# A change to a kernel

A Trainium2 kernel in raw Bass. Each change is traced through the code before it is run; then its result is given, and at the end why.

## The inputs

The reference program's inputs, by name, type and shape:

~~~text
x: float32 [16, 64, 256]
ctx_768: float32 [16, 1024, 192]
L0_xattn_Wq: float32 [256, 256]
L0_xattn_bq: float32 [256]
L0_xattn_Wk: float32 [256, 192]
L0_xattn_bk: float32 [256]
L0_xattn_Wv: float32 [256, 192]
L0_xattn_bv: float32 [256]
L0_attn_w_qkv: float32 [256, 768]
L0_attn_ln_w: float32 [256]
L0_attn_w_proj: float32 [256, 256]
L0_ffn_gate_w: float32 [8, 256]
L0_ffn_w1: float32 [8, 256, 704]
L0_ffn_w2: float32 [8, 704, 256]
L0_ffn_w3: float32 [8, 256, 704]
L0_ffn_sw1: float32 [256, 384]
L0_ffn_sw2: float32 [384, 256]
L0_ffn_sw3: float32 [256, 384]
L1_xattn_Wq: float32 [256, 256]
L1_xattn_bq: float32 [256]
L1_xattn_Wkv: float32 [512, 192]
L1_xattn_bkv: float32 [512]
L1_xattn_Wo: float32 [256, 256]
L1_xattn_bo: float32 [256]
L1_attn_attention_mask: int32 [4, 512]
L1_attn_ln_attn_g: float32 [256]
L1_attn_ln_attn_b: float32 [256]
L1_attn_Wq: float32 [256, 256]
L1_attn_bq: float32 [256]
L1_attn_Wk: float32 [256, 256]
L1_attn_bk: float32 [256]
L1_attn_Wv: float32 [256, 256]
L1_attn_bv: float32 [256]
L1_attn_ln_conv_g: float32 [256]
L1_attn_ln_conv_b: float32 [256]
L1_attn_conv_w: float32 [256, 64, 4]
L1_attn_conv_b: float32 [256]
L1_attn_ln_boom_g: float32 [256]
L1_attn_ln_boom_b: float32 [256]
L1_attn_Wb: float32 [1024, 256]
L1_attn_bb: float32 [1024]
L1_attn_Wu: float32 [256, 1024]
L1_attn_bu: float32 [256]
L1_ffn_router_W: float32 [256, 8]
L1_ffn_router_b: float32 [8]
L1_ffn_W1: float32 [8, 256, 1024]
L1_ffn_b1: float32 [8, 1024]
L1_ffn_W2: float32 [8, 1024, 256]
L1_ffn_b2: float32 [8, 256]
L2_xattn_Wq: float32 [256, 512]
L2_xattn_Wk: float32 [192, 512]
L2_xattn_Wv: float32 [192, 512]
L2_xattn_Wo: float32 [512, 256]
L2_xattn_bo: float32 [256]
L2_attn_theta_log: float32 [128]
L2_attn_nu_log: float32 [128]
L2_attn_gamma_log: float32 [128]
L2_attn_B_re: float32 [128, 256]
L2_attn_B_im: float32 [128, 256]
L2_attn_C_re: float32 [256, 128]
L2_attn_C_im: float32 [256, 128]
L2_attn_D: float32 [256]
L2_ffn_Wg: float32 [256, 8]
L2_ffn_bg: float32 [8]
L2_ffn_W1: float32 [8, 256, 1024]
L2_ffn_W2: float32 [8, 256, 1024]
L2_ffn_W3: float32 [8, 1024, 256]
L3_xattn_Wq: float32 [256, 512]
L3_xattn_Wk: float32 [192, 512]
L3_xattn_Wv: float32 [192, 512]
L3_xattn_Wo: float32 [512, 256]
L3_xattn_bo: float32 [256]
L3_attn_in_proj_w: float32 [256, 1024]
L3_attn_conv_w: float32 [512, 1, 3]
L3_attn_conv_b: float32 [512]
L3_attn_x_proj_w: float32 [512, 544]
L3_attn_dt_proj_w: float32 [512, 512]
L3_attn_dt_proj_b: float32 [512]
L3_attn_out_proj_w: float32 [512, 256]
L3_attn_A_log: float32 [512, 16]
L3_attn_D_param: float32 [512]
L3_ffn_k0: bool [512, 1024]
L3_ffn_k1: bool [1024, 1024]
L3_ffn_k2: bool [1024, 256]
L3_ffn_s0: float32 []
L3_ffn_s1: float32 []
L3_ffn_s2: float32 []
~~~

## The kernel

This version passes the check below. Parts that the changes do not touch are left out, as marked.

~~~python
import concourse.bass as bass
from concourse import mybir
from contextlib import ExitStack
F32 = mybir.dt.float32
F32R = mybir.dt.float32r
U8 = mybir.dt.uint8
I32 = mybir.dt.int32
ALU = mybir.AluOpType
ACT = mybir.ActivationFunctionType
AX = mybir.AxisListType
P = 128
B, S, D = 16, 64, 256
# ... lines 13 to 15 left out
SK, CC = 1024, 192
C1 = CC - P
KT = SK // P
HALF = 512
HT = NT // 2
# ... lines 21 to 23 left out
class Chip:
    SEMS = 36
    def __init__(self, nc):
# ... lines 27 to 46 left out
        self.keys_in = [nc.alloc_semaphore(f"keys_in_{n}") for n in range(4)]
        self.context_in = [nc.alloc_semaphore(f"context_in_{n}") for n in range(4)]
# ... lines 49 to 63 left out
class Stage:
    def __init__(self, chip):
        self.chip, self.nc = chip, chip.nc
# ... lines 67 to 76 left out
    def sbuf(self, *shape, dtype=F32):
        self.chip.names = n = self.chip.names + 1
        return self.stack.enter_context(self.nc.sbuf_tensor(f"buf{n}", list(shape), dtype))
    def psum(self, *shape):
        self.chip.names = n = self.chip.names + 1
        return self.stack.enter_context(self.nc.psum_tensor(f"acc{n}", list(shape), F32))
    def sems(self, n):
        return [self.mine.pop() for _ in range(n)]
# ... lines 85 to 94 left out
    def __init__(self, eng, sem, base=0):
        self.eng, self.sem, self.base, self.n = eng, sem, base, 0
# ... lines 97 to 101 left out
    def __init__(self, chip, st, src, twice=False, ahead=False):
        self.src, self.twice, self.n, self.ahead = src, twice, chip.norm, ahead
# ... lines 104 to 142 left out
        self.chip, self.statistics, self.keep, self.tiles = chip, statistics, keep, tiles
        self.links = 0
        self.rooted, self.inverted, self.normed, self.turned = st.sems(4)
        chip.normed_tiles = tiles
# ... lines 147 to 185 left out
class FirstHalf:
    def __init__(self, chip, st, statistics, keep, dst, banks):
        self.chip, self.statistics, self.keep, self.dst, self.banks = chip, statistics, keep, dst, banks
        self.scaled, self.by_act, self.by_dve, self.turned = st.sems(4)
        chip.normed_tiles = HT
# ... lines 191 to 197 left out
    def on_vector(self, dve, measure):
        n, src = self.chip.norm, self.statistics.src
# ... lines 200 to 208 left out
    def on_scalar(self, act):
        n, src = self.chip.norm, self.statistics.src
# ... lines 211 to 234 left out
        self.chip, self.landed = chip, landed
    def one_tile(self, dve, c, X, j):
        chip, n = self.chip, self.chip.norm
# ... lines 238 to 269 left out
        self.loads = [(self.x_part[:, :, :], w["L3_attn_x_proj_wT"]), (self.dt[:, :, :], w["L3_attn_dt_proj_w"])]
        self.filled, self.copied, self.kept = chip.step_filled, chip.step_copied, chip.step_kept
# ... lines 272 to 289 left out
    for _ in range(n):
# ... lines 291 to 307 left out
def normed_jobs(chip, src, keep, dst, ident, jobs, loads=(), gain=None, twice=False, sets=(), setup=None, early=None,
                at=None, then=None, nbanks=4, also=None, stats=None, own=None, each_half=None, rest_at=None, ahead=None, both=False):
    nc = chip.nc
    n = chip.norm
    first, chip.normed_tiles = chip.normed_tiles, 0
    late, chip.late = chip.late, None
# ... lines 314 to 346 left out
        for _, _, _, on, _ in jobs:
# ... lines 348 to 492 left out
def matmul_jobs(chip, jobs, loads, setup=None, nbanks=6, then=None, stats=None, twice=False, ahead=(), also=None, first=None,
                between=None):
    nc = chip.nc
    with Stage(chip) as st:
# ... lines 497 to 501 left out
        for _, _, on, _ in jobs:
# ... lines 503 to 533 left out
        def _(act):
            for dst, src in loads[1::2]:
                act.dma_start(dst, src).then_inc(loaded, 16)
            if loads:
                act.wait_ge(loaded, 16 * len(loads))
# ... lines 539 to 549 left out
        def _(dve):
            if loads:
                dve.wait_ge(loaded, 16 * len(loads))
# ... lines 553 to 576 left out
def copy_out(dst):
    def write(eng, acc):
        return eng.copy(dst, acc) if is_scalar_engine(eng) else eng.tensor_copy(dst, acc)
    return write
def is_scalar_engine(eng):
    return eng.engine == mybir.EngineType.Activation
def halves(h):
    return slice(h * HALF, (h + 1) * HALF)
# ... lines 585 to 589 left out
        self.chip = chip
# ... lines 591 to 594 left out
        self.loads = [(self.par[:, n:n + 1], w["L2_attn_" + x]) for n, x in enumerate(("theta_log", "nu_log", "gamma_log"))
                      ] + [(self.restart[:, :], w["L2_attn_restart"].partition_broadcast(P))]
# ... lines 597 to 599 left out
        chip, par = self.chip, self.par
# ... lines 601 to 611 left out
        for part in (6.28125, 0.0019350051879882812, 3.0199e-07):
# ... lines 613 to 645 left out
def lru(chip, X, xn, xnT, ident, w, front, ahead):
# ... lines 647 to 649 left out
    with ExitStack() as es:
# ... lines 651 to 655 left out
        part, drive = [sb(P, HALF) for _ in range(4)], [sb(P, HALF) for _ in range(2)]
# ... lines 657 to 661 left out
        def recurrence(st, turned, banks, features, act_steps, statistics, next_norm):
            driven, steps, turned_back, read_out, added = st.sems(5)
            out = [turned[n % 2][n // 2] for n in range(4)]
            def on_pe(pe):
# ... lines 666 to 675 left out
                for j in range(NT):
                    if j % 4 == 0:
                        pe.wait_ge(turned_back, j // 4 + 1)
                    if j >= 4:
                        pe.wait_ge(added, j - 3)
# ... lines 681 to 686 left out
                pe.wait_ge(added, 5)
            def on_dve(dve):
# ... lines 689 to 714 left out
                for j in range(NT):
                    dve.wait_ge(read_out, j + 1)
                    dve.tensor_tensor(X[:, j, :], X[:, j, :], out[j % 4][:, 0:D], ALU.add).then_inc(added, 1)
                    dve.wait_ge(added, j + 1)
# ... lines 719 to 725 left out
        normed_jobs(chip, X, xn, xnT, ident, [],
                    loads=[(Cre[:, :], w["C_re"]), (Cim[:, :], w["C_im"]), (Dd[:, :, :], w["D"])],
# ... lines 728 to 744 left out
        chip.names = n = chip.names + 1
# ... lines 746 to 752 left out
def binary_mlp(chip, X, xn, xnT, ident, w, front, ahead):
# ... lines 754 to 756 left out
    with ExitStack() as es:
# ... lines 758 to 767 left out
        def mlp(st, turned, banks, features, act_steps, statistics, next_norm):
            (scaled, x_split, filled, evicted, rounded, split_by_dve, split_by_pool, bits_by_act, bits_by_dve,
             finished, stored) = st.sems(11)
# ... lines 771 to 879 left out
        normed_jobs(chip, X, xn, x_upper, ident, [],
                    loads=[(sc[:, n:n + 1], w[f"s{n}"].partition_broadcast(P)) for n in range(3)],
# ... lines 882 to 886 left out
def conv_pool_mlp(chip, X, xn, xnT, ident, w, front, ahead):
# ... lines 888 to 891 left out
    with ExitStack() as es:
# ... lines 893 to 898 left out
        with ExitStack() as inner:
# ... lines 900 to 906 left out
            def convolved(st, turned, banks, features, act_steps, statistics, next_norm):
                biased, filled, summed = st.sems(3)
# ... lines 909 to 932 left out
            normed_jobs(chip, X, H, lambda c, h: hp[:, c, h * 8:h * 8 + 8, PAD:], ident, [],
                        loads=[(W[:, n, :, :], w["W" + x]) for n, x in enumerate("qkv")] +
# ... lines 935 to 938 left out
        def pooled(st, turned, banks, features, act_steps, statistics, next_norm):
# ... lines 940 to 943 left out
            projected, evicted, queries_pooled, keyed, keys_pooled, valued, added = st.sems(7)
# ... lines 945 to 981 left out
            def on_dve(dve):
# ... lines 983 to 1000 left out
                def by_values(j):
# ... lines 1002 to 1004 left out
                    if j >= 2:
                        dve.wait_ge(added, j - 1)
# ... lines 1007 to 1009 left out
                    dve.tensor_tensor(H[:, j, :], H[:, j, :], t_sb[j % 2][:, :], ALU.add).then_inc(added, 1)
                    dve.wait_ge(added, j + 1)
# ... lines 1012 to 1027 left out
        normed_jobs(chip, H, xn, aT, ident, [], gain=gains[:, 1], stats=H, ahead=xn, own=pooled,
                    then={"act": lambda act, done: work["act"](act)})
# ... lines 1030 to 1039 left out
        normed_jobs(chip, H, xn, aT, ident, jobs, gain=gains[:, 2], rest_at=2, own=add_bias)
# ... lines 1041 to 1049 left out
        matmul_jobs(chip, jobs, [], stats=X, ahead=ahead)
E = 8
def peeled(eng, n, first=1, last=0):
# ... lines 1053 to 1059 left out
def gate_products(chip, X, xn, xnT, ident, gate, gate_bias, logits, loads):
    jobs = []
    for j in range(NT):
        def write(eng, acc, j=j):
# ... lines 1064 to 1067 left out
    normed_jobs(chip, X, xn, xnT, ident, jobs, loads=loads, both=True, then={"dve": lambda dve, done: chip.wait_far(dve)})
class Choice:
# ... lines 1070 to 1074 left out
        self.hit, self.rest, self.ex, self.place = (sb(P, NT, E) for _ in range(4))
        self.part, self.top, self.best = sb(P, K, NT, E), sb(P, NT), sb(P, NT)
    def choose(self, c, dve, descending):
        wide = [P, NT, E]
        for k in range(self.K):
            left = self.logits[:, :, :]
            if k:
                c.link(dve.scalar_tensor_tensor(out=self.rest[:, :, :], in0=self.picks[:, 0, :, :], scalar=-3.0e38,
                                                in1=left, op0=ALU.mult, op1=ALU.add))
                left = self.rest[:, :, :]
# ... lines 1085 to 1110 left out
    def rows(self, c, dve, row):
        wide = [P, self.K, NT, E]
        c.link(dve.tensor_tensor(self.part[:, :, :, :], self.picks[:, :, :, :],
                                 self.place[:, :, :].unsqueeze(1).broadcast_to(wide), ALU.mult))
        c.link(dve.tensor_reduce(row[:, :, :].rearrange("p k j -> p (k j)"),
                                 self.part[:, :, :, :].rearrange("p k j e -> p (k j) e"), AX.X, ALU.add))
    def shift(self, dve):
        return dve.tensor_tensor(self.rest[:, :, :], self.logits[:, :, :],
                                 self.top[:, :].unsqueeze(2).broadcast_to([P, NT, E]), ALU.subtract)
    def exponent(self, act):
        return act.activation(self.ex[:, :, :], self.rest[:, :, :], ACT.Exp)
    def weigh(self, c, dve, scale, over_all):
        K = self.K
        wide = [P, K, NT, E]
        c.link(dve.tensor_tensor(self.part[:, :, :, :], self.picks[:, :, :, :],
                                 self.ex[:, :, :].unsqueeze(1).broadcast_to(wide), ALU.mult))
        c.link(dve.tensor_reduce(scale[:, :, :].rearrange("p k j -> p (k j)"),
                                 self.part[:, :, :, :].rearrange("p k j e -> p (k j) e"), AX.X, ALU.add))
# ... lines 1129 to 1142 left out
def routed_experts(chip, X, xn, xnT, ident, logits, K, tables, width, gated, loads_of, ahead, shared=None, step=None):
# ... lines 1144 to 1149 left out
    RING = 4
    with ExitStack() as es:
# ... lines 1152 to 1184 left out
        with Stage(chip) as st:
# ... lines 1186 to 1201 left out
            up_in, down_in, row_in, written = st.sems(2), st.sems(2), st.sems(2), st.sems(2)
            steps, ranked, numbered, placed, tabled, shifted, exp_done = st.sems(7)
# ... lines 1204 to 1207 left out
            (padded, turned, taken_ready, up_filled, silu_done, hid_ready, down_filled, given_ready,
             rest_filled, rest_done, first_added, added, earlier_written, all_written) = st.sems(14)
# ... lines 1210 to 1233 left out
            def _(sync):
# ... lines 1235 to 1241 left out
                def weights(n, i, x):
# ... lines 1243 to 1245 left out
                    for dst, src in to_up:
                        sync.dma_start(dst, src).then_inc(up_in[x], 16)
                    if bias:
                        wait_past(sync, hid_ready, (n - 1) * M)
                        for dst, src in to_bias:
                            sync.dma_start(dst, src).then_inc(chip.up_bias_in[x], 16)
                    wait_past(sync, given_ready if bias else down_filled, n - 1)
                    for dst, src in to_down:
                        sync.dma_start(dst, src).then_inc(down_in[x], 16)
# ... lines 1255 to 1279 left out
                if step:
                    sync.wait_ge(step.kept, 4 * 16)
# ... lines 1282 to 1302 left out
            def _(pe):
# ... lines 1304 to 1381 left out
                pe.wait_ge(added, 2)
# ... lines 1383 to 1437 left out
            def _(dve):
# ... lines 1439 to 1502 left out
                def measure(j):
                    dve.wait_ge(*landed(j))
                    dve.scalar_tensor_tensor(out=X[:, j, :], in0=back[:, j, :], scalar=scale[:, 0, j:j + 1],
                                             in1=X[:, j, :], op0=ALU.mult, op1=ALU.add).then_inc(added, 1)
                    dve.wait_ge(added, j + 1)
# ... lines 1508 to 1548 left out
        routed_experts(chip, X, xn, xnT, ident, logits, 1, tables, 1024, False, loads_of, ahead, step=chip.step_parts)
# ... lines 1550 to 1555 left out
        self.chip, self.w = chip, w
# ... lines 1557 to 1563 left out
def capacity_experts(chip, X, xn, xnT, ident, w, front, ahead):
# ... lines 1565 to 1571 left out
    RING = 4
    with ExitStack() as es:
# ... lines 1574 to 1601 left out
        with Stage(chip) as st:
# ... lines 1603 to 1615 left out
            up_in, down_in, row_in, written, written_early = (st.sems(2) for _ in range(5))
            scattered, gathered = chip.slots_scattered, chip.slots_gathered
            (turned, taken_ready, up_filled, silu_done, hid_ready, down_filled, out_ready, turned_back, given_ready,
             added, steps, ranked, numbered, placed, found, shifted, exp_done) = st.sems(17)
# ... lines 1620 to 1674 left out
            def _(pe):
# ... lines 1676 to 1740 left out
                pe.wait_ge(added, NT + 2)
# ... lines 1742 to 1776 left out
            def _(dve):
# ... lines 1778 to 1783 left out
                def add_early():
                    for j in range(NT):
                        if j % 4 == 0:
                            dve.wait_ge(chip.slots_gathered_early[j // 4], 64)
                        dve.scalar_tensor_tensor(out=X[:, j, :], in0=back_early[:, j, :], scalar=scale[:, 1, j:j + 1],
                                                 in1=X[:, j, :], op0=ALU.mult, op1=ALU.add).then_inc(added, 1)
                def measure(j):
                    dve.wait_ge(*landed(j))
                    dve.wait_ge(added, NT + j)
                    dve.scalar_tensor_tensor(out=X[:, j, :], in0=back[:, j, :], scalar=scale[:, 0, j:j + 1],
                                             in1=X[:, j, :], op0=ALU.mult, op1=ALU.add).then_inc(added, 1)
                    dve.wait_ge(added, NT + j + 1)
# ... lines 1796 to 1826 left out
                        dve.wait_ge(silu_done, n + 1)
                        dve.tensor_tensor(hid[:, m, :], sil[:, n % RING, :], acc_up[n % RING][:, 1, 0:CAP], ALU.mult
                                          ).then_inc(hid_ready, 1)
                        if e and m == 2:
                            give_out(e - 1)
                give_out(E - 1)
                add_early()
                next_norm.on_vector(dve, measure)
def one_head_xattn_front(chip, w):
    Wq, bq = front_views(chip, (DC, D), (DC,))
    return (Wq, bq), [(Wq[:, :, :], w["Wq"]), (bq, w["bq"])]
# ... lines 1838 to 1843 stand in the diff
        ct0, ct1 = [[sb(P, SK) for _ in range(2)] for _ in range(RING)], [[sb(P, HALF) for _ in range(2)] for _ in range(RING)]
        q0, q1, of_bias = sb(P, T), sb(P, T), sb(P, PAIRS)
        weights = QueryWeights(chip, sb, front)
        out0, out1 = sb(P, D), sb(C1 + 1, D)
        def load_keys(sync, p):
            for x in range(2):
                b, r = 2 * p + x, p % RING
                sync.dma_start(ct0[r][x][:, :], w["ctxT"][b, 0:P]).then_inc(chip.keys_in[r], 16)
                for h in range(2):
                    sync.dma_start(ct1[r][x][h * C1:h * C1 + C1, :], w["ctxT"][b, P:CC, halves(h)]
                                   ).then_inc(chip.keys_in[r], 16)
        def load_context(sync, p):
            for x in range(2):
                sync.dma_start(ctx[p % RING][x][:, :, :], w["ctx"][2 * p + x]).then_inc(chip.context_in[p % RING], 16)
        def load_first(sync):
            chip.load_far(sync, [(out0[:, :], w["Wv"][0:P]), (out1[0:C1, :], w["Wv"][P:CC]), (out1[C1:C1 + 1, :], w["bv"])])
        def load_pairs(*pairs):
            def load(sync):
                for p in pairs:
                    load_keys(sync, p)
# ... lines 1864 to 1883 left out
                        then={"dve": lambda dve, done: chip.wait_far(dve)})
        with Stage(chip) as st:
            probs = [st.sbuf(P, SK) for _ in range(2)]
            probsT = [st.sbuf(P, KT, P) for _ in range(2)]
            mixed = st.sbuf(P, CC)
            m0, m1 = st.sbuf(P, P), st.sbuf(C1 + 1, P)
            negmax, shift, total, inverse = (st.sbuf(P, PAIRS) for _ in range(4))
            acc_s = [st.psum(P, SK) for _ in range(2)]
            acc_t = st.psum(P, KT, P)
            acc_m = st.psum(P, HALF)
# ... lines 1894 to 1900 stand in the diff
            block = st.block()
            @block.sync
            def _(sync):
# ... lines 1904 to 1920 stand in the diff
                        for x in range(2):
                            b, to = 2 * p + x, slice(x * S, x * S + S)
                            pe.matmul(s[to, halves(h)], q0[:, b * S:b * S + S], ct0[r][x][:, halves(h)],
                                      start=True, stop=False)
                    for h in range(2):
                        for x in range(2):
                            b, to, at = 2 * p + x, slice(x * S, x * S + S), slice(h * C1, h * C1 + C1)
                            ins = pe.matmul(s[to, halves(h)], q1[at, b * S:b * S + S], ct1[r][x][at, :],
                                            start=False, stop=True)
                    ins.then_inc(scored, 1)
                def turn_mixed(p):
                    pe.wait_ge(mixed_ready, p + 1)
                    pe.transpose(acc_m0, mixed[:, 0:P], ident[:, :])
                    pe.transpose(acc_m1, mixed[:, P:CC], ident[:, :]).then_inc(mixed_turned, 1)
                def turn(p):
                    pe.wait_ge(exp_done, p + 1)
                    if p:
                        pe.wait_ge(turned_copied, p)
                    for k in range(KT):
                        ins = pe.transpose(acc_t[:, k, :], probs[p % 2][:, tile(k)], ident[:, :])
                    ins.then_inc(turned, 1)
                def output(p):
                    pe.wait_ge(mixed_copied, p + 1)
                    if p == 0:
                        pe.wait_ge(ones_ready, 1)
                    if p:
                        pe.wait_ge(added, p)
                    pe.matmul(acc_y[:, 0:D], m0[:, :], out0[:, :], start=True, stop=False)
                    pe.matmul(acc_y[:, 0:D], m1[:, :], out1[:, :], start=False, stop=True).then_inc(y_filled, 1)
                def mix(p):
                    r = p % RING
                    pe.wait_ge(chip.context_in[r], 32 * (p // RING) + 32)
                    pe.wait_ge(turned_copied, p + 1)
                    if p:
                        pe.wait_ge(mixed_copied, p)
                    for k in range(KT):
                        for x in range(2):
                            to = slice(x * S, x * S + S)
                            ins = pe.matmul(acc_o[to, :], probsT[p % 2][:, k, to], ctx[r][x][:, k, :],
# ... lines 1960 to 1965 left out
                        pe.wait_ge(exp_done, PAIRS - 1)
                        next_norm.turn(pe, lambda c, j: first_features[:, c, tile(j)])
                    if i >= 3:
                        turn_mixed(i - 3)
                    if 1 <= i <= PAIRS:
                        turn(i - 1)
                    if i >= 3:
                        output(i - 3)
                    if 2 <= i <= PAIRS + 1:
                        mix(i - 2)
                idle_products(chip, pe, acc_s[1], 4)
# ... lines 1977 to 1982 stand in the diff
            def _(act):
                chip.phases.sines(act)
                def exponent(p):
                    act.wait_ge(shift_ready, p + 1)
                    if p >= 2:
                        act.wait_ge(turned, p - 1)
                    act.activation(probs[p % 2][:, :], acc_s[p % 2][:, :], ACT.Exp, bias=shift[:, p:p + 1],
                                   accum_out=total[:, p:p + 1]).then_inc(exp_done, 1)
                def keep_mixed(p):
                    act.wait_ge(mixed_turned, p + 1)
                    if p:
                        act.wait_ge(y_filled, p)
# ... lines 1995 to 2000 stand in the diff
                        exponent(i)
                next_norm.copy(act, lambda c: first_features[:, c, :], xnT)
                next_norm.wait_normed(act)
                statistics.root(act)
            @block.vector
            def _(dve):
                def largest(p):
                    v = slice(p, p + 1)
                    dve.wait_ge(scored, p + 1)
                    dve.tensor_reduce(negmax[:, v], acc_s[p % 2][:, :], AX.X, ALU.max, negate=True).then_inc(max_ready, 1)
                    dve.wait_ge(max_ready, p + 1)
                    dve.scalar_tensor_tensor(out=shift[:, v], in0=negmax[:, v], scalar=of_bias[:, v], in1=of_bias[:, v],
                                             op0=ALU.subtract, op1=ALU.add).then_inc(shift_ready, 1)
                def keep(p):
# ... lines 2015 to 2017 left out
                    dve.tensor_copy(probsT[p % 2][:, :, :], acc_t[:, :, :]).then_inc(turned_copied, 1)
                def scale(p):
                    v = slice(p, p + 1)
                    dve.reciprocal(inverse[:, v], total[:, v]).then_inc(inverse_ready, 1)
                    dve.wait_ge(inverse_ready, p + 1)
                    dve.wait_ge(mixed_filled, p + 1)
                    if p:
                        dve.wait_ge(mixed_turned, p)
                    dve.tensor_scalar(mixed[:, :], acc_o, inverse[:, v], None, ALU.mult).then_inc(mixed_ready, 1)
                def add(p):
                    dve.wait_ge(y_filled, p + 1)
                    dve.tensor_tensor(X[:, p, :], X[:, p, :], acc_y[:, 0:D], ALU.add).then_inc(added, 1)
                    dve.wait_ge(added, p + 1)
# ... lines 2031 to 2036 stand in the diff
                        keep(i - 1)
                    if i >= 3:
                        add(i - 3)
                    if 2 <= i <= PAIRS + 1:
                        dve.wait_ge(exp_done, i - 1)
                        scale(i - 2)
                statistics.close(dve)
class QueryWeights:
    def __init__(self, chip, sb, front):
        self.chip = chip
# ... lines 2047 to 2050 left out
    def loads(self, w):
# ... lines 2052 to 2079 left out
def load_tokens(chip, X, ident, w, load_first, load_later, weights):
    with Stage(chip) as st:
        spread, filled, phases_in = st.sems(3)
        acc_whole, acc_rest = st.psum(P, DC, 2 * P), st.psum(P, HALF)
        acc_row, acc_bias = acc_rest[:, 0:D], acc_rest[:, D:D + DC + 1]
        zeroed, eps_set, ident_in = st.sems(3)
        x_in = st.sems(4)
# ... lines 2087 to 2102 left out
        def _(act):
            for to, source in chip.phases.loads:
                act.dma_start(to, source).then_inc(phases_in, 16)
            act.wait_ge(phases_in, 16 * len(chip.phases.loads))
# ... lines 2107 to 2119 left out
        def _(sync):
# ... lines 2121 to 2124 left out
            for to, source in chip.first_loads + weights.loads(w):
# ... lines 2126 to 2131 left out
def attend_eight(chip, X, xn, xnT, q0, q1, Wv0, Wv1, Wo, bias, first, w, ident, ahead):
# ... lines 2133 to 2137 left out
    with Stage(chip) as st:
        ct0, ct1, ctx = [first[0], st.sbuf(P, SK)], [first[1], st.sbuf(P, HALF)], [first[2], st.sbuf(P, KT, CC)]
# ... lines 2140 to 2151 left out
        keys_in, ctx_in = st.sems(2), st.sems(2)
        (scored, part_most, most_ready, most_turned, top_ready, top_spread, spread_copied, shifted, exp_done, adding,
         partial_ready, summed, inverse_ready, mixed, mixed_copied, values_filled, values_ready, y_filled, added,
         biased, ones_ready) = st.sems(21)
# ... lines 2156 to 2162 left out
        def _(sync):
            st.clear_other_set(sync)
            chip.load_far(sync, ahead)
            for b in range(1, B):
                x = b % 2
                if b >= 2:
                    sync.wait_ge(scored, 4 * b - 4)
                sync.dma_start(ct0[x][:, :], w["ctxT"][b, 0:P]).then_inc(keys_in[x], 16)
                for h in range(2):
                    sync.dma_start(ct1[x][h * C1:h * C1 + C1, :], w["ctxT"][b, P:CC, halves(h)]
                                   ).then_inc(keys_in[x], 16)
                if b >= 2:
                    sync.wait_ge(mixed, 2 * b - 2)
                sync.dma_start(ctx[x][:, :, :], w["ctx"][b]).then_inc(ctx_in[x], 16)
# ... lines 2177 to 2200 left out
        def _(pe):
            def scores(p):
# ... lines 2203 to 2205 left out
                elif y == 0:
                    pe.wait_ge(keys_in[x], 48 * ((b - 1) // 2) + 48)
                for n in range(KT):
                    if p and n % 4 == 0:
                        pe.wait_ge(shifted, 2 * p - 1 + n // 4)
                    pe.matmul(acc_s[:, n, :], ct0[x][:, tile(key_tile(n))], q0[:, b, 4 * y:4 * y + 4, :],
                              start=(n % 2 == 0), stop=False)
                for n in range(2):
                    for i in range(2):
                        for h in range(2):
                            at, k = slice(h * C1, h * C1 + C1), 2 * n + i
                            ins = pe.matmul(acc_s[:, 4 * n + 2 * h + i, :], ct1[x][at, tile(k)],
                                            q1[at, b, 4 * y:4 * y + 4, :], start=False, stop=(i == 1))
                    ins.then_inc(scored, 1)
# ... lines 2220 to 2231 left out
            def mix_wide(p, following):
# ... lines 2233 to 2237 left out
                if p:
                    pe.wait_ge(mixed_copied, p)
                for n in range(KT):
# ... lines 2241 to 2246 left out
                    pe.matmul(acc_m[:, 0:ROWS], ctx[x][:, key_tile(n), 0:P], probsT[y][:, n, :], start=(n == 0),
                              stop=(n == KT - 1))
            def mix_rest(p):
                x, y = p // 2 % 2, p % 2
                for n in range(KT):
                    for s in range(2):
                        ins = pe.matmul(acc_m[s * C1:s * C1 + C1, 2 * P:3 * P], ctx[x][:, key_tile(n), P:CC],
# ... lines 2254 to 2268 left out
            def project_values(g):
                pe.wait_ge(mixed_copied, 4 * g + 4)
                if g:
                    pe.wait_ge(added, g)
                for i in range(HEADS // 2):
                    for s in range(2):
                        pe.matmul(acc_v[s * C1:s * C1 + C1, i, :], Wv0[:, i, s * C1:s * C1 + C1],
# ... lines 2276 to 2280 left out
            def project_out(g):
# ... lines 2282 to 2284 left out
                ins.then_inc(y_filled, 1)
# ... lines 2286 to 2311 left out
        def _(act):
# ... lines 2313 to 2321 left out
            def keep(p):
# ... lines 2323 to 2328 left out
                act.copy(m1[g % 2][:, 2 * e:2 * e + 2, at:at + S],
                         acc_m[:, 2 * P:3 * P].rearrange("p (h s) -> p h s", s=S)).then_inc(mixed_copied, 1)
# ... lines 2331 to 2344 left out
        def _(dve):
            def find_most(p):
                for n in range(2):
                    dve.wait_ge(scored, 2 * p + n + 1)
# ... lines 2349 to 2371 left out
            def add(g):
                if g == 0:
                    dve.wait_ge(biased, 1)
                dve.wait_ge(y_filled, g + 1)
                dve.tensor_tensor(X[:, g, :], X[:, g, :], acc_y, ALU.add).then_inc(added, 1)
                dve.wait_ge(added, g + 1)
# ... lines 2378 to 2394 left out
def eight_head_xattn(chip, X, xn, xnT, ident, w, Wq, ahead):
# ... lines 2396 to 2398 left out
    with ExitStack() as es:
# ... lines 2400 to 2402 left out
        ct0, ct1, ctx = sb(P, SK), sb(P, HALF), sb(P, KT, CC)
        def first_batch(sync):
            sync.dma_start(ct0[:, :], w["ctxT"][0, 0:P]).then_inc(chip.first_keys_in, 16)
            for h in range(2):
                sync.dma_start(ct1[h * C1:h * C1 + C1, :], w["ctxT"][0, P:CC, halves(h)]).then_inc(chip.first_keys_in, 16)
            sync.dma_start(ctx[:, :, :], w["ctx"][0]).then_inc(chip.first_context_in, 16)
            chip.first_keys += 3
            chip.first_contexts += 1
        with ExitStack() as inner:
# ... lines 2412 to 2423 left out
            normed_jobs(chip, X, xn, xnT, ident, jobs,
                        loads=[(WkT[:, :, :], w["WkT"]), (Wv0[:, :, :], w["Wv0"]), (Wv1[:, :, :], w["Wv1"]),
# ... lines 2426 to 2428 left out
            for i in range(MC):
                for t, qd in enumerate((q0, q1)):
                    for h in range(2):
                        for e in range(2):
                            at = slice(e * DH, e * DH + DH)
                            def write(eng, acc, qd=qd, n=2 * i + e, h=h):
                                dst = qd[:, 8 * h:8 * h + 8, n, :]
                                src = acc.rearrange("p (b s) -> p b s", s=S)
                                return eng.copy(dst, src) if is_scalar_engine(eng) else eng.tensor_copy(dst, src)
# ... lines 2438 to 2440 left out
        attend_eight(chip, X, xn, xnT, q0, q1, Wv0, Wv1, Wo, bias, (ct0, ct1, ctx), w, ident, ahead)
# ... lines 2442 to 2444 left out
def sixteen_head_xattn(chip, X, xn, xnT, ident, w, front, ahead):
# ... lines 2446 to 2450 left out
    UNITS = 4
    HT = KT // 2
    with ExitStack() as es:
# ... lines 2454 to 2460 left out
        def first_batch(sync):
            sync.dma_start(first_ct0[:, :], w["ctxT"][0, 0:P]).then_inc(chip.first_keys_in, 16)
            for g in range(2):
                sync.dma_start(first_ct1[g * C1:g * C1 + C1, :], w["ctxT"][0, P:CC]).then_inc(chip.first_keys_in, 16)
# ... lines 2465 to 2469 left out
        for h in range(2):
            for m in range(DC):
                def write(eng, acc, m=m, h=h):
                    src = acc.rearrange("p (b s) -> p b s", s=S)
                    for t in range(2):
                        dst = a[:, 8 * h:8 * h + 8, m, t, :]
                        if is_scalar_engine(eng):
                            ins = eng.activation(dst, src, ACT.Identity, bias=shift[:, m, t:t + 1], scale=side[:, t:t + 1])
                        else:
                            ins = eng.tensor_scalar(dst, src, bq[:, m:m + 1], side[:, t:t + 1], ALU.add, ALU.mult)
# ... lines 2480 to 2482 left out
        normed_jobs(chip, X, xn, xnT, ident, jobs,
                    loads=[(Wk0[:, :], w["Wk"][0:P]), (Wkv1[0:C1, :], w["Wk"][P:CC]),
                           (Wv0[:, :], w["Wv"][0:P]), (Wkv1[C1:P, :], w["Wv"][P:CC]), (Wo[:, :, :], w["Wo"]),
# ... lines 2486 to 2488 left out
        with Stage(chip) as st:
            ct0, ct1 = [first_ct0, st.sbuf(P, SK)], [first_ct1, st.sbuf(P, SK)]
# ... lines 2491 to 2495 left out
            low, gap, factor, part = st.sbuf(P, UNITS), st.sbuf(P, 2, UNITS), st.sbuf(P, 2, UNITS), st.sbuf(P, 2, UNITS)
# ... lines 2497 to 2500 left out
            acc_t = [st.psum(P, HT, P) for _ in range(2)]
# ... lines 2502 to 2504 left out
            ctx_in = st.sems(2)
            (scored, max_ready, exp_done, turned, copied_by_dve, copied_by_act, mixed, low_ready, gap_ready, factor_ready,
             part_ready, whole_ready, inverse_ready, weight_ready, spread_ready, spread_turned, scale_ready, scaled_ready,
             both_ready, mixed_ready, y_filled, added, kv_filled, kv_ready, biased) = st.sems(25)
            statistics = Statistics(chip, st, X, twice=True)
            block = st.block()
            first_banks = [acc_k[:, :], acc_t[0].rearrange("p k r -> p (k r)"), acc_t[1].rearrange("p k r -> p (k r)"),
# ... lines 2512 to 2517 left out
            def _(sync):
                st.clear_other_set(sync)
                chip.load_far(sync, ahead)
                for b in range(1, B):
# ... lines 2522 to 2524 left out
                    sync.dma_start(ct0[x][:, :], w["ctxT"][b, 0:P]).then_inc(ctx_in[x], 16)
                    for g in range(2):
                        sync.dma_start(ct1[x][g * C1:g * C1 + C1, :], w["ctxT"][b, P:CC]).then_inc(ctx_in[x], 16)
                chip.wait_far(sync)
            @block.gpsimd
            def _(pool):
# ... lines 2531 to 2534 left out
                for q in range(QUADS):
# ... lines 2536 to 2539 left out
                    pool.tensor_tensor(part[:, :, :], factor[:, :, :], total[:, x, :, :], ALU.mult).then_inc(part_ready, 1)
                    pool.wait_ge(part_ready, q + 1)
                    pool.tensor_tensor(whole[:, :], part[:, 0, :], part[:, 1, :], ALU.add).then_inc(whole_ready, 1)
# ... lines 2543 to 2553 left out
            def _(pe):
# ... lines 2555 to 2562 left out
                def project(n):
# ... lines 2564 to 2571 left out
                    pe.matmul(keys, Wkv1[0:C1, tile(j // 2)], ct1[x][0:C1, halves(j % 2)], start=True, stop=False)
                    for t in range(2):
                        pe.matmul(values[:, t * D:(t + 1) * D], ct1[x][C1:P, tile(2 * j + t)], Wkv1[C1:P, :],
                                  start=(t == 0), stop=False)
                    for t in range(2):
                        ins = pe.matmul(values[:, t * D:(t + 1) * D], ct0[x][:, tile(2 * j + t)], Wv0[:, :],
                                        start=False, stop=(t == 1))
                    ins.then_inc(kv_filled, 1)
                    pe.matmul(keys, Wk0[:, tile(j // 2)], ct0[x][:, halves(j % 2)], start=False, stop=True
                              ).then_inc(kv_filled, 1)
                def scores(s):
# ... lines 2583 to 2589 left out
                    for i in range(UNITS):
                        at = slice(32 * i, 32 * i + 32)
                        pe.matmul(acc_s[i][:, :], a[at, b, c, :, :], kT[b % 2][at, c, halves(h)], start=True, stop=True
                                  ).then_inc(scored, 1)
                def turn(s, i):
# ... lines 2595 to 2601 left out
                    for k in range(HT):
                        ins = pe.transpose(acc_t[i % 2][:, k, :], probs[s % 2][:, i, tile(k)], ident[:, :])
                    ins.then_inc(turned, 1)
                def mix(s):
# ... lines 2606 to 2611 left out
                    if s >= 9 and s % 8 == 1:
                        pe.wait_ge(added, s // 8)
# ... lines 2614 to 2627 left out
                def output(g):
                    pe.wait_ge(mixed_ready, 4 * g + 4)
                    for c in range(DC):
                        ins = pe.matmul(acc_y, mT[g % 2][:, c, :], Wo[:, c, :], start=(c == 0), stop=(c == DC - 1))
                    ins.then_inc(y_filled, 1)
# ... lines 2633 to 2653 left out
            def _(act):
                def project_out(n):
                    b, j = n // 2 // PER_BATCH, n // 2 % PER_BATCH
                    act.wait_ge(kv_filled, n + 1)
                    if n % 2:
                        if j == 0 and b >= 2:
                            act.wait_ge(scored, UNITS * PER_BATCH * (b - 1))
# ... lines 2661 to 2679 left out
                def keep_last(s):
# ... lines 2681 to 2683 left out
                    act.copy(probsT[:, s % 2, 3, :, :], acc_t[1][:, :, :]).then_inc(copied_by_act, 1)
# ... lines 2685 to 2699 left out
            def _(dve):
                def largest(s, i):
                    dve.wait_ge(scored, UNITS * s + i + 1)
# ... lines 2703 to 2710 left out
                def keep(s, i):
# ... lines 2712 to 2714 left out
                    dve.tensor_copy(probsT[:, s % 2, i, :, :], acc_t[i % 2][:, :, :]).then_inc(copied_by_dve, 1)
# ... lines 2716 to 2718 left out
                def finish(q):
# ... lines 2720 to 2728 left out
                    if g >= 2 and q % 4 == 0:
                        dve.wait_ge(y_filled, g - 1)
                    dve.scalar_tensor_tensor(out=mT[g % 2][:, c, at:at + S], in0=both[:, 0:S], scalar=bv[:, c:c + 1],
                                             in1=both[:, S:2 * S], op0=ALU.add, op1=ALU.add).then_inc(mixed_ready, 1)
                def add(g):
                    if g == 0:
                        dve.wait_ge(biased, 1)
                    dve.wait_ge(y_filled, g + 1)
                    dve.tensor_tensor(X[:, g, :], X[:, g, :], acc_y, ALU.add).then_inc(added, 1)
                    dve.wait_ge(added, g + 1)
# ... lines 2739 to 2760 left out
def selective_scan(chip, X, xn, xnT, ident, w, front, ahead):
# ... lines 2762 to 2764 left out
    with ExitStack() as es:
# ... lines 2766 to 2776 left out
        with ExitStack() as inner:
# ... lines 2778 to 2806 left out
            normed_jobs(chip, X, xn, xnT, ident, jobs,
                        loads=[(A[:, :, :], w["A_log"]), (Dp[:, :], w["D_param"]), (dtb[:, :], w["dt_proj_b"]),
# ... lines 2809 to 2812 left out
        with ExitStack() as inner:
# ... lines 2814 to 2817 left out
            with Stage(chip) as st:
# ... lines 2819 to 2822 left out
                (projected, rows_kept, filled, magnitude, exp_done, links, raised, log_done, du_ready, turned, copied,
                 last_copied, rows_turned, rows_ready, rates_ready, kept) = st.sems(16)
# ... lines 2825 to 2831 left out
                def _(sync):
                    st.clear_other_set(sync)
                    sync.wait_ge(rows_kept, 2)
                    sync.dma_start(rows_dram, bc[NS:2 * NS, :]).then_inc(kept, 16)
                    sync.wait_ge(kept, 16)
# ... lines 2837 to 2924 left out
                def _(dve):
                    chain = Chain(dve, links)
                    def part(q):
# ... lines 2928 to 2956 left out
        ROUNDS, UNITS = C // 2 * NS, C * NS
        with Stage(chip) as st:
# ... lines 2959 to 2962 left out
            rows_in = st.sems(2)
            (diag_ready, exp_done, driven, scanned, read_by_pool, read_by_dve, paired, summed, kept, gated) = st.sems(10)
# ... lines 2965 to 2978 left out
            def _(pe):
# ... lines 2980 to 2989 left out
                def add_up(n):
                    q, y = n // 4, n % 2
                    if n % (2 * NS) < 2 and n >= 2 * NS:
                        pe.wait_ge(kept, y + 1)
# ... lines 2994 to 3030 left out
            def _(dve):
# ... lines 3032 to 3048 left out
                def keep(c, sums):
                    dve.wait_ge(summed, sums)
                    dve.scalar_tensor_tensor(out=u[:, c, :], in0=u[:, c, :], scalar=Dp[:, c:c + 1], in1=acc_y[c % 2][:, :],
                                             op0=ALU.mult, op1=ALU.add).then_inc(kept, 1)
# ... lines 3053 to 3060 left out
                dve.wait_ge(kept, C)
# ... lines 3062 to 3064 left out
            def _(pool):
                def gates(c):
                    pool.wait_ge(kept, c + 1)
# ... lines 3068 to 3094 left out
        matmul_jobs(chip, jobs, [], stats=X, ahead=ahead,
                    between={1 + n: first_signs(n % DC, n // DC) for n in range(4)})
# ... lines 3097 to 3099 left out
def local_attention(chip, X, xn, xnT, ident, w, W, ahead):
# ... lines 3101 to 3103 left out
    with ExitStack() as es:
# ... lines 3105 to 3109 left out
        with ExitStack() as inner:
# ... lines 3111 to 3161 left out
            normed_jobs(chip, X, xn, xnT, ident, jobs,
                        loads=[(Wp[:, :, :], w["w_proj"]), (mask[:, :], w["side"]), (lnw[:, :], w["ln_w"]),
# ... lines 3164 to 3169 left out
            with Stage(chip) as st:
# ... lines 3171 to 3173 left out
                units = [(0, 0, 0), (0, 1, 0), (1, 0, 0), (1, 1, 0), (1, 0, 1), (1, 1, 1)]
# ... lines 3175 to 3210 left out
        with Stage(chip) as st:
# ... lines 3212 to 3216 left out
            acc_t = st.psum(P, 4, P)
# ... lines 3218 to 3220 left out
            (scored, max_ready, shifted, exp_done, summed, inverted, normed, turned, turned_copied, mixed, mixed_copied,
             y_filled, added, late_kept) = st.sems(14)
# ... lines 3223 to 3243 left out
            def _(pe):
                def scores(g):
# ... lines 3246 to 3262 left out
                    ins.then_inc(scored, 1)
                def turn(g, x):
                    pe.wait_ge(normed, g + 1)
                    if g or x:
                        pe.wait_ge(turned_copied, 2 * g + x)
# ... lines 3268 to 3272 left out
                def mix(g):
                    pe.wait_ge(turned_copied, 2 * g + 2)
                    if g:
                        pe.wait_ge(mixed_copied, g)
# ... lines 3277 to 3290 left out
                def output(g):
                    pe.wait_ge(mixed_copied, g + 1)
                    if g:
                        pe.wait_ge(added, g)
                    for i in range(4):
                        ins = pe.matmul(acc_y[:, 0:D], mT[g % 2][:, i, :], Wp[:, i, :], start=(i == 0), stop=(i == 3))
                    ins.then_inc(y_filled, 1)
# ... lines 3298 to 3310 left out
            def _(act):
# ... lines 3312 to 3314 left out
                def keep(g, x):
# ... lines 3316 to 3318 left out
                    act.copy(probsT[g % 2][:, x, :, :], acc_t[:, :, :]).then_inc(turned_copied, 1)
                def keep_mixed(g):
                    act.wait_ge(mixed, g + 1)
                    if g >= 2:
                        act.wait_ge(y_filled, g - 1)
# ... lines 3324 to 3326 left out
                    ins.then_inc(mixed_copied, 1)
# ... lines 3328 to 3344 left out
            def _(dve):
                def shift(g):
                    t, m = blocks(probs[g % 3]), largest[g % 2]
                    s = acc_s[g % 2].rearrange("p y i s -> p (y i) s")
                    dve.wait_ge(scored, g + 1)
# ... lines 3350 to 3376 left out
def program(nc, w, out, stages):
    chip = Chip(nc)
    with ExitStack() as es:
# ... lines 3380 to 3382 left out
        ident = es.enter_context(nc.sbuf_tensor("identity", [P, P], F32))
        zeros = chip.zeros = es.enter_context(nc.sbuf_tensor("zeros", [P, D], F32))
        chip.sent_rows = nc.dram_tensor("rows_sent", [TILES * P, D], F32, kind="Internal").ap()
        chip.done_rows = nc.dram_tensor("rows_done", [TILES * P, D], F32, kind="Internal").ap()
        slots = E * int(T / E * 1.25)
        chip.slots_sent = nc.dram_tensor("slots_sent", [slots + E * T, D], F32, kind="Internal").ap()
        chip.slots_done = nc.dram_tensor("slots_done", [slots + 1, D], F32, kind="Internal").ap()
        chip.slots_early = nc.dram_tensor("slots_early", [slots - slots // E + 1, D], F32, kind="Internal").ap()
        chip.sent, chip.done = (r.rearrange("(n p) d -> n p d", p=P) for r in (chip.sent_rows, chip.done_rows))
        chip.norm = Norm(buffers(chip, es))
        chip.late_rows = es.enter_context(nc.sbuf_tensor("late_rows", [P, HT, D], F32))
        chip.row_int = es.enter_context(nc.sbuf_tensor("row_int", [P, 2, NT], I32))
        chip.late_scale = es.enter_context(nc.sbuf_tensor("late_scale", [P, HT], F32))
        chip.phases = Phases(chip, buffers(chip, es), w)
        chip.front = es.enter_context(nc.sbuf_tensor("first_weights", [P, FRONT], F32))
# ... lines 3398 to 3401 left out
        chip.first_loads = fronts[0][1]
        chip.ident = ident
        chip.out = out
        chip.step_weights = nc.dram_tensor("step_weights", [P, 4, HALF], F32, kind="Internal").ap()
# ... lines 3406 to 3424 left out
def layouts(inputs):
# ... lines 3426 to 3470 left out
    for p in ("L2_xattn_", "L3_xattn_"):
# ... lines 3472 to 3477 left out
        rest = np.zeros((2, C1, 4, 2, 64), np.float32)
# ... lines 3479 to 3561 left out
~~~

## The check

Each version is built for the chip and then run in the instruction-level simulator with its race detector on. The run must end, and the outputs must be finite and agree with the reference within bounds. A version can fail by a data race, a semaphore race, a deadlock, NaN or inf, wrong values, a read of memory that it has not written, or a refusal by the build. The simulator fills memory that was never written with NaN and refuses most reads of bytes that still belong to an earlier tile.

## Change 1, to the kernel above

~~~diff
--- before.py
+++ after.py
@@ -1838,6 +1838,7 @@
 def one_head_xattn(chip, X, xn, xnT, ident, w, front, ahead):
     nc = chip.nc
     PAIRS, RING = NT, 4
+    TURNED, PARTS = 4, 6
     with ExitStack() as es:
         sb = buffers(chip, es)
         ctx = [[sb(P, KT, CC) for _ in range(2)] for _ in range(RING)]
@@ -1894,7 +1895,7 @@
             acc_o, acc_m0, acc_m1 = acc_m[:, 0:CC], acc_m[:, D:D + P], acc_m[0:C1, D + P:D + 2 * P]
             acc_y = st.psum(P, HALF)
             (ones_ready, scored, max_ready, shift_ready, exp_done, turned, turned_copied, mixed_filled, inverse_ready,
-             mixed_ready, mixed_turned, mixed_copied, y_filled, added) = st.sems(14)
+             mixed_ready, mixed_turned, mixed_copied, y_filled, added, keys_turned, keys_by_act, keys_by_dve, rest_ready) = st.sems(18)
             statistics = Statistics(chip, st, X, ahead=True)
             next_norm = Ahead(chip, st, statistics, xn, 6)
             first_features = acc_s[0].rearrange("p (c t) -> p c t", c=DC)
@@ -1904,17 +1905,49 @@
                 st.clear_other_set(sync)
                 load_pairs(3)(sync)
                 for p in range(RING, PAIRS):
-                    sync.wait_ge(scored, p - RING + 1)
-                    load_keys(sync, p)
+                    if p != TURNED:
+                        sync.wait_ge(scored, p - RING + 1)
+                        load_keys(sync, p)
                     sync.wait_ge(mixed_filled, p - RING + 1)
                     load_context(sync, p)
                 chip.load_far(sync, ahead)
                 chip.wait_far(sync)
+            rest = [st.sbuf(P, 4, 2 * C1) for _ in range(2)]
+            def keys_part(u):
+                r, x, part = TURNED % RING, u // 3, u % 3
+                return ct1[r][x][:, :] if part == 2 else ct0[r][x][:, halves(part)]
+            def turned_part(u):
+                return acc_t[:, 4 * (u % 2):4 * (u % 2) + 4, :]
+            def keep_keys(eng, units, kept):
+                for u in units:
+                    eng.wait_ge(keys_turned, u + 1)
+                    copy_out(keys_part(u).rearrange("p (k s) -> p k s", s=P))(eng, turned_part(u)).then_inc(kept, 1)
             @block.tensor
             def _(pe):
+                def turn_keys():
+                    r = TURNED % RING
+                    pe.wait_ge(chip.context_in[r], 32 * (TURNED // RING) + 32)
+                    pe.wait_ge(turned_copied, TURNED - 1)
+                    pe.wait_ge(scored, TURNED - RING + 1)
+                    for u in range(PARTS):
+                        x, part = u // 3, u % 3
+                        if u >= 2:
+                            pe.wait_ge((keys_by_act, keys_by_dve)[u % 2], u // 2)
+                        if part == 2:
+                            pe.wait_ge(rest_ready, x + 1)
+                        for q in range(4):
+                            src = rest[x][:, q, :] if part == 2 else ctx[r][x][:, 4 * part + q, 0:P]
+                            ins = pe.transpose(turned_part(u)[:, q, :], src, ident[:, :])
+                        ins.then_inc(keys_turned, 1)
+                    pe.wait_ge(keys_by_act, PARTS // 2)
+                    pe.wait_ge(keys_by_dve, PARTS // 2)
                 def scores(p):
                     r, s = p % RING, acc_s[p % 2]
-                    pe.wait_ge(chip.keys_in[r], 96 * (p // RING) + 96)
+                    if p == TURNED:
+                        turn_keys()
+                    else:
+                        loads = p // RING - (r == TURNED % RING and p > TURNED)
+                        pe.wait_ge(chip.keys_in[r], 96 * loads + 96)
                     if p >= 2:
                         pe.wait_ge(exp_done, p - 1)
                     for h in range(2):
@@ -1977,6 +2010,10 @@
             @block.gpsimd
             def _(pool):
                 chip.phases.table(pool)
+                pool.wait_ge(chip.context_in[TURNED % RING], 32 * (TURNED // RING) + 32)
+                for x in range(2):
+                    pool.tensor_copy(rest[x][:, :, :].rearrange("p k (h c) -> p h k c", h=2),
+                                     ctx[TURNED % RING][x][:, :, P:CC].rearrange("p (h k) c -> p h k c", h=2)).then_inc(rest_ready, 1)
                 next_norm.normalise(pool, range(0, HT))
                 next_norm.normalise(pool, range(HT, next_norm.tiles))
             @block.scalar
@@ -1995,6 +2032,8 @@
                     act.copy(m0[:, :], acc_m0)
                     act.copy(m1[0:C1, :], acc_m1).then_inc(mixed_copied, 1)
                 for i in range(PAIRS + 3):
+                    if i == TURNED:
+                        keep_keys(act, range(0, PARTS, 2), keys_by_act)
                     if i >= 3:
                         keep_mixed(i - 3)
                     if i < PAIRS:
@@ -2031,6 +2070,8 @@
                     statistics.tile(dve, p)
                 dve.memset(m1[C1:C1 + 1, :], 1.0).then_inc(ones_ready, 1)
                 for i in range(PAIRS + 3):
+                    if i == TURNED:
+                        keep_keys(dve, range(1, PARTS, 2), keys_by_dve)
                     if i < PAIRS:
                         largest(i)
                     if 1 <= i <= PAIRS:
~~~

### Trace

1. The hunks in order.
- Constants `TURNED, PARTS = 4, 6`.
- Four more semaphores: `keys_turned`, `keys_by_act`, `keys_by_dve`, `rest_ready`; `st.sems(14)` becomes `st.sems(18)`.
- Sync skips `load_keys(sync, 4)` and its `scored` wait.
- New SBUF pair `rest`, two of [128, 4, 128], with the helpers `keys_part`, `turned_part`, `keep_keys`.
- PE gains `turn_keys`, which writes `acc_t`; `scores(4)` calls it in place of the `keys_in` wait.
- Pool copies `ctx[0][x][:, :, P:CC]` into `rest`.
- ACT and DVE copy `acc_t` into `ct0[0]` and `ct1[0]` at `i == TURNED`.

2. Names and space. The tuple has 14 old names plus 4, so 18, matching `sems(18)`. `SEMS = 36`; the printed lines of a stage elsewhere take 5×2 + 17 = 27 before its norm objects, and those of another 8 + 7 + 14 = 29. Here 18 plus those of Statistics and Ahead look modest, though the split of the pool is left out. `rest` costs 2 × 4 × 128 × 4 = 4096 bytes per partition. The full SBUF total cannot be formed, since `FRONT` and the far buffers are left out. The visible parts are 49152 for `ctx`, 32768 for `ct0`, 16384 for `ct1`, 8192 for `q0`/`q1`, roughly 18 KB of stage buffers, and X, xn and xnT, near 150 KB against 208 KB usable.

3. Is the geometry right? `ct0[r][x]` holds channels 0..127 by 1024 keys. For part 0, q=0..3, the source is `ctx[0][x][:, q, 0:P]` (keys on partitions, channels free). Its transpose is channels by 128 keys and lands in column block q of `halves(0)`. Part 1 takes k = 4..7 into `halves(1)`. The mixing matmul pairs `probsT[..][:, k, to]` with `ctx[r][x][:, k, :]`, and `turn` takes `probs[..][:, tile(k)]`, so block k of `ctx` is keys `tile(k)` in score order. The definition of `tile` is left out, but a contiguous 128-wide slice is the only form that fits an SK row of 8 tiles here.

4. The rest part. The target is `ct1[h*C1 + c, j]` for channel P+c of key h*512 + j, from `load_keys`. Pool writes `rest[x][:, k, h*64+c] = ctx[:, 4h+k, 128+c]`. Transposing `rest[x][:, q, :]` gives row h*64+c, columns q*128.. of half h. That equals the target; all 128 rows and 512 columns are written. The views are partition plus three free dims, all SBUF, so legal for this GpSimd copy, since GpSimd cannot access PSUM. The fp32 transposes move values unchanged in kind, and ACT and DVE write fp32 into SBUF.

5. PSUM banks. `acc_t` is [128, 8, 128] fp32, 4096 bytes, two banks. `turned_part(u)` is exactly one bank, u even low, u odd high. Four transposes fill a bank; nothing there accumulates across them, so a cleared written bit does no harm.
- u=0 and u=1: guarded by `pe.wait_ge(turned_copied, TURNED - 1)` = 3, meaning keep(0..2) finished. The last turn before `scores(4)` is turn(2) at i=3, so 3 covers every outstanding reader.
- u=2: waits `keys_by_act` ≥ 1, ACT's copy of u=0. u=3: `keys_by_dve` ≥ 1. u=4: act ≥ 2. u=5: dve ≥ 2.
- Afterwards both counts must reach 3, so turn(3), which writes both banks and waits only on `turned_copied` ≥ 3, comes after every key copy.
ACT reads only even units and DVE only odd ones, so the two never meet in a bank. As the Trainium skill's PSUM page demands, the order is by bank.

6. Could an overwrite of `ct0[0]` race with scores(0) or with the DMA of pair 0? `keep_keys` waits `keys_turned` ≥ u+1, incremented by a PE transpose after `pe.wait_ge(scored, 1)`. The scored increment sits on the last matmul of scores(0), which itself followed `keys_in[0]` ≥ 96 (6 DMAs of 16). Both are ordered. Reading back: `scores(4)` starts after three increments from each copier, covering units 0,2,4 and 1,3,5.

7. Context data. `context_in[0]` gets 32 from pair 0 and 32 from pair 4; both PE and Pool wait 64, so every increment is needed, and no partial DMA count can satisfy them. Pair 4's load is issued after `mixed_filled` ≥ 1, which follows PE's wait for 32. No later pair uses slot 0 (PAIRS is 8), so nothing overwrites `ctx[0]` while Pool or PE reads it. `rest_ready` ≥ x+1 precedes the part-2 transposes; the rest buffers are written once each.

8. Is there a cycle around i=4? PE in scores(4) needs the following.
- `context_in[0]` = 64: sync needs mixed_filled 1, from mix(0) at PE i=2. Sync at p=4 no longer waits for anything later, and its first wait in the loop is this one.
- `turned_copied` = 3: DVE i=3 runs keep(2), which needs turn(2) at PE i=3.
- `rest_ready`: Pool waits only for the same context after `phases.table`, whose body is left out.
- ACT reaches i=4 after keep_mixed(0) (turn_mixed(0), PE i=3) and exponent(3) (shift 4, from scored 4; turned ≥ 2, turn(1)).
- DVE reaches i=4 after add(0) (output(0) at PE i=3) and scale(1) (mix(1) at PE i=3, exp_done 3).
All belong to PE trips at or before 3. ACT and DVE then serve the keys before keep_mixed(1) and largest(4), neither of which PE needs inside `turn_keys`. Progress continues.

9. The other pairs. p=5: r=1, loads = 1 − False, wait 192, and sync has loaded pairs 1 and 5. p=6 and 7 are alike. p=0: loads 0, wait 96. `keys_in[0]` finishes at 96 instead of 192; no printed line outside this layer waits on it. The dropped `scored` ≥ 1 wait on sync guarded only `ct0[0]`/`ct1[0]`; p=5 still waits scored ≥ 2.

10. `rest` is entered on the stage stack after `st.block()`, so it is released before the block closes. No allocation comes between, and the release has no printed effect on the instructions. The late Pool start delays only `normalise`, needed near i = PAIRS or later, after pair 4's context has landed anyway.

11. Weighing: no fault was found in order, counts, layout or legality. The riskiest access is the reuse of `acc_t` and of slot 0's keys by two copiers; the `turned_copied` wait of 3 and the closing waits `pe.wait_ge(keys_by_act, PARTS // 2)` and `pe.wait_ge(keys_by_dve, PARTS // 2)` close it. What remains is unseen space and the late allocation. The forecast is that the version will pass.

Verdict before the run: it passes the check (chance of passing: 86 in 100).

### Result

The version passed the check. It also gave the right result on a Trainium2 chip.

## Why change 1 passed

A near version deadlocked:

~~~text
DeadlockException: Deadlock detected!
simulate(): machine quiescent with 19 timeline(s) still parked — deadlock:
  core 0 I-348: parked on SemWait { wait: SyncWait { sync_type: semaphore, id: 128, ant_name: Some("stage_0_28"), wait_mode: sem_ge_imm, wait_value: Some(3), wait_reg: None }, receive_overhead_ns: 0 }
  core 0 I-487: parked on SemWait { wait: SyncWait { sync_type: semaphore, id: 120, ant_name: Some("stage_0_20"), wait_mode: sem_ge_imm, wait_value: Some(1), wait_reg: None }, receive_overhead_ns: 12 }
[cut]
~~~

From that version to this one:

~~~diff
--- before.py
+++ after.py
@@ -2033,8 +2033,8 @@
                     act.copy(m1[0:C1, :], acc_m1).then_inc(mixed_copied, 1)
                 for i in range(PAIRS + 3):
+                    if i == TURNED:
+                        keep_keys(act, range(0, PARTS, 2), keys_by_act)
                     if i >= 3:
                         keep_mixed(i - 3)
-                    if i == TURNED:
-                        keep_keys(act, range(0, PARTS, 2), keys_by_act)
                     if i < PAIRS:
                         exponent(i)
~~~

The change makes PE stop at the start of `scores(4)`, before its first matmul, until ACT has copied key tiles out of `acc_t`. In `turn_keys`, unit 2 waits `keys_by_act` ≥ 1, and the function ends at `keys_by_act` ≥ 3. ACT must therefore reach `keep_keys` without needing anything PE issues after `scores(4)`. The line `if i == TURNED: keep_keys(act, ...)`, placed ahead of `keep_mixed(i - 3)`, ensures this. At i = 4 ACT's copies need only `keys_turned`.

In the near version `keep_mixed(1)` came first. It waits `mixed_turned` ≥ 2, which `turn_mixed(1)` supplies in PE's trip 4. The call of `scores` is not printed; the cycle requires it to come before `turn_mixed` in the trip. PE then waits for ACT and ACT for PE.

The message names semaphores by number only. If `mine.pop()` counts down from 35 through the tuple, `stage_0_20` is `keys_by_act`, and its value 1 is PE's wait at unit 2. `stage_0_28` is then `mixed_filled` with value 3, sync's wait for pair 6. Both are likely and fit the cycle.

The deciding rule comes from the code: each engine runs its own stream in order, so a wait placed before an increment delays it.

The trace in hindsight. Step 8 decided it: ACT and DVE "serve the keys before keep_mixed(1) and largest(4)". That is the order the near version broke, though the last step ranks the reuse of `acc_t` as riskiest.

Step 8 has one false number, "exp_done 3": at i = 3 the printed wait before `scale(1)` is `dve.wait_ge(exp_done, i - 1)`, so 2. The conclusion stands. Step 5 says that turn(3) waits only on `turned_copied` ≥ 3; the printed `turn` also waits `exp_done` ≥ 4, which does not weaken the bank argument.

Step 8 also rests on the left-out place of `scores` in PE's trip, step 3 on the left-out `tile`, and step 10 on how the stage stack and `st.block()` behave. Step 2 left the space total open. The pass settles that the build found room and that the late allocation was accepted; the chip's right result is a separate run.

To carry over. When a producer engine is made to wait mid-trip for a copy by another engine, check that in that same trip the copier reaches the copy before any wait that only the producer's later work can meet.
